# A change to a kernel

A Trainium2 kernel in raw Bass. Each change is traced through the code before it is run; then its result is given, and at the end why.

## The inputs

From the reference program:

~~~python
kernel_name = 'mk_metaformer_d2_conv_nchw768_r4_e2e7c2'
~~~

The reference program's inputs, by name, type and shape:

~~~text
x: float32 [16, 192, 16, 16]
L0_conv_Wg: float32 [16, 192, 192]
L0_conv_bg: float32 [16, 192]
L0_ffn_gate_w: float32 [192, 8]
L0_ffn_w_up: float32 [8, 192, 768]
L0_ffn_b_up: float32 [8, 768]
L0_ffn_w_down: float32 [8, 768, 192]
L0_ffn_b_down: float32 [8, 192]
L1_conv_Wq: float32 [192, 192]
L1_conv_Wk: float32 [192, 192]
L1_conv_Wv: float32 [192, 192]
L1_conv_Wb: float32 [192, 12]
L1_conv_Wo: float32 [192, 192]
L1_ffn_Wg: float32 [192, 8]
L1_ffn_W1: float32 [8, 192, 768]
L1_ffn_b1: float32 [8, 768]
L1_ffn_W2: float32 [8, 768, 192]
L1_ffn_b2: float32 [8, 192]
~~~

## The kernel

This version passes the check below. Parts that the changes do not touch are left out, as marked.

~~~python
from contextlib import ExitStack
import concourse.bass as bass
from concourse import mybir
F32 = mybir.dt.float32
I32 = mybir.dt.int32
U32 = mybir.dt.uint32
ALU = mybir.AluOpType
ACT = mybir.ActivationFunctionType
AX_X = mybir.AxisListType.X
P = 128
def spread(ap, axis, n):
    wide = ap.unsqueeze(axis)
    shape = list(wide.shape)
    shape[axis] = n
    return wide.broadcast_to(shape)
def repeat(eng, trips, body):
    body(0)
# ... lines 18 to 23 stand in the diff
    return not isinstance(i, int)
class Order:
    def __init__(self, eng, sem):
        self.eng, self.sem, self.base, self.k, self.it, self.per = eng, sem, 0, 0, 0, 0
    def mark(self, ins):
        ins.then_inc(self.sem, 1)
        self.k += 1
        return ins
    def wait(self):
        self.eng.wait_ge(self.sem, self.it * self.per + (self.base + self.k))
    def trip(self, i, per):
        self.it, self.per, self.k = i, per, 0
    def end_trip(self):
        assert self.k == self.per, f"the body leaves {self.k} marks"
    def leave(self, trips):
        self.base, self.k, self.it, self.per = self.base + self.per * trips, 0, 0, 0
def metaformer(nc, x, conv_w, conv_b, moe_args, delta_args, out, stages=9):
    B, C, H, W = x.shape
    L = H * W
    T = B * L
    NT = T // P
    CK = C // 2
    NG = conv_w.shape[0]
    GS = 4
    E = moe_args[0][0].shape[1]
    FF = moe_args[0][1].shape[2]
    FK = FF // P
    FH = FF // 2
    SLOT_TILES = 2 * NT + E
# ... lines 53 to 55 left out
    with ExitStack() as top:
        def sb(name, shape, dt=F32, ctx=top):
            return ctx.enter_context(nc.sbuf_tensor(name, shape, dt))
        def ps(name, shape, dt=F32, ctx=top):
            return ctx.enter_context(nc.psum_tensor(name, shape, dt))
        def sem(name):
            return top.enter_context(nc.semaphore(name))
# ... lines 63 to 66 left out
        res = sb("res", [P, NT, C])
        ident = sb("ident", [P, P])
        ones = sb("ones", [P, P])
        before = sb("before", [P, P])
# ... lines 71 to 74 left out
        lane_no = sb("lane_no", [P, 1])
        eps = {e: sb(f"eps{n}", [P, 1]) for n, e in enumerate((1e-5, 1e-6))}
        mu_var = sb("mu_var", [P, NT, 2])
        rstd = sb("rstd", [P, NT])
        bn = sb("bn", [P, GS, 6])
        aggr = sb("aggr", [P, GS, 2])
        fence = sb("fence", [P, 1])
        const_pool = sem("const_pool")
        with ExitStack() as c, nc.Block() as block:
            iota_i = sb("iota_i", [P, P], I32, c)
            @block.gpsimd
            def _(pool):
# ... lines 87 to 95 left out
                order.mark(pool.affine_select(out=ident[:], in_=ident[:], compare_op=ALU.not_equal, fill=1.0,
                                              base=0, pattern=[[-1, P]], channel_multiplier=1))
                order.mark(pool.affine_select(out=before[:], in_=before[:], compare_op=ALU.is_gt, fill=0.0,
                                              base=0, pattern=[[1, P]], channel_multiplier=-1))
                for dst, n, step, mult in ((expert_no, E, 1, 0), (tile_no, LISTED, 1, 0), (lane_no, 1, 0, 1)):
                    order.mark(pool.iota(iota_i[:, 0:n], pattern=[[step, n]], base=0, channel_multiplier=mult))
# ... lines 102 to 137 stand in the diff
            best = sb(nm("best"), [P, NT, 1], ctx=ctx)
            pick = sb(nm("pick"), [P, NT, 2, E], ctx=ctx)
            rank = sb(nm("rank"), [P, NT, 2], ctx=ctx)
            prob = sb(nm("prob"), [P, NT, 2], ctx=ctx)
# ... lines 142 to 149 stand in the diff
                idx = sb(nm("idx"), [P, Q, 8], U32, ctx=rc)
                idf = sb(nm("idf"), [P, Q, 2], ctx=rc)
                taken = sb(nm("taken"), [P, Q, E], ctx=rc)
                carry = sb(nm("carry"), [P, Q + 1, E], ctx=rc)
# ... lines 154 to 160 stand in the diff
                tilesi = sb(nm("tilesi"), [P, E], I32, ctx=rc)
                tiles = sb(nm("tiles"), [P, E], ctx=rc)
                upto = sb(nm("upto"), [P, E], ctx=rc)
                base = sb(nm("base"), [P, E], ctx=rc)
                wide = sb(nm("wide"), [P, NT * 2, E], ctx=rc)
                past = sb(nm("past"), [P, LISTED, E], ctx=rc)
                skipped = sb(nm("skipped"), [P, LISTED, E], ctx=rc)
                lf = sb(nm("lf"), [P, 4, LISTED], ctx=rc)
# ... lines 169 to 182 stand in the diff
                        sp.dma_start(gate[:], gate_w.rearrange("(k c) e -> c k e", k=2)).then_inc(gate_in, 16)
# ... lines 184 to 216 stand in the diff
                        act.activation(ex[:], ex[:], ACT.Exp).then_inc(exp_done, 1)
# ... lines 218 to 225 stand in the diff
                                        pool.indirect_dma_start(
                                            expert_rows, bass.IndirectOffsetOnAxis(row[:, u, q, k:k + 1], 0),
                                            xn[:, u, q, :], None).then_inc(scattered[u], 16)
                        repeat(pool, TRIPS, body)
                        pool.wait_ge(pad_ready, 1)
# ... lines 231 to 258 stand in the diff
                                    order.mark(v.max(top8[:, q, :], lg[:, q, :]))
                                order.wait()
                                order.mark(v.tensor_copy(best[:, group, :], top8[:, :, 0:1]))
                                for q in range(Q):
                                    order.mark(v.max_index(idx[:, q, :], top8[:, q, :], lg[:, q, :]))
                                order.wait()
                                order.mark(v.tensor_copy(idf[:], idx[:, :, 0:2]))
                                order.wait()
                                chosen = pick[:, group, :, :]
                                order.mark(v.tensor_tensor(
# ... lines 269 to 275 stand in the diff
                                order.wait()
                                for q in range(Q):
                                    ins = v.tensor_tensor(carry[:, q + 1, :], carry[:, q, :], taken[:, q, :], ALU.add)
                                    ins.then_inc(carried, 1)
                                    v.wait_ge(carried, g * Q + (q + 1))
                                v.nop().then_inc(carry_ready, 1)
# ... lines 282 to 285 left out
                                order.wait()
                                order.mark(v.tensor_reduce(rank[:, group, :], mine[:], AX_X, ALU.add))
                                order.wait()
                                order.mark(v.scalar_tensor_tensor(rowf[:], idf[:], float(REGION), rank[:, group, :],
                                                                  ALU.mult, ALU.add))
                                order.wait()
# ... lines 292 to 298 stand in the diff
                            order.wait()
                        v.tensor_tensor(ex[:], logits[:], best[:].broadcast_to([P, NT, E]),
                                        ALU.subtract).then_inc(exp_in, 1)
# ... lines 302 to 328 left out
                        v.wait_ge(exp_done, 1)
                        step(v.tensor_reduce(den[:], ex[:], AX_X, ALU.add))
                        step(v.reciprocal(den[:], den[:]))
# ... lines 332 to 337 stand in the diff
                h = sb(nm("h"), [P, 2, FF], ctx=tc)
                hT = sb(nm("hT"), [P, 2, FK, P], ctx=tc)
# ... lines 340 to 349 left out
                TRIPS = SLOT_TILES // 2
                rows_of_tiles = expert_rows.rearrange("(t p) c -> t p c", p=P)
                out_tiles = slot_out.rearrange("(t p) c -> t p c", p=P)
                with nc.Block() as block:
                    @block.sync
                    def _(sp):
                        def load(tile, u):
                            r = sp.value_load(listed[0:1, 1, bass.ds(tile, 1)], min_val=0, max_val=E * REGION // P - 1)
                            sp.dma_start(xt[:, u, :], rows_of_tiles[bass.ds(r, 1), :, :].rearrange("t p c -> (t p) c")).then_inc(x_in[u], 16)
                        for u in range(2):
                            load(u, u)
                        def body(i):
                            for u in range(2):
                                sp.wait_ge(xT_psum, i * 2 + (u + 1))
                                load(i * 2 + (u + 2), u)
# ... lines 365 to 368 left out
                    def _(pe):
# ... lines 370 to 421 left out
                        def body(i):
                            for u in range(2):
                                turn(i * 2 + (u + 1), 1 - u)
                                hidden(i * 2 + (u + 1), 1 - u)
                        repeat(act, TRIPS, body)
                    @block.vector
                    def _(v):
# ... lines 429 to 443 left out
                    def _(pool):
                        def body(i):
                            for u in range(2):
                                pool.wait_ge(y_ready, i * 2 + (u + 1))
                                pool.dma_start(out_tiles[bass.ds(i * 2 + u, 1), :, :].rearrange("t p c -> (t p) c"), y[:, u, :]).then_inc(y_out[u], 16)
                        repeat(pool, TRIPS, body)
                        for u in range(2):
# ... lines 451 to 479 stand in the diff
                                v.scalar_tensor_tensor(one(res, i * 4 + u), got[:, u, 0, :], prob[:, at, 0], one(res, i * 4 + u),
                                                       ALU.mult, ALU.add).then_inc(half_added, 1)
# ... lines 482 to 488 stand in the diff
            D = C // NH
            K = 16
            HB = P // (L // K)
            HALVES = B // HB
            HT = NT // HALVES
# ... lines 494 to 500 stand in the diff
            area1 = sb("area1", [P, 2 * K * P * 2 // 2], ctx=ctx)
            tT = area1[0:CK, :].rearrange("c (k t) -> c k t", k=2)
# ... lines 503 to 509 left out
            wqT = sb("wqT", [CK, 2, P, X], ctx=ctx)
            AREA3 = max(4 * 8 * CK + 8 * C, 4 * HB * X + 8 * C + 4 * C + 16 * CK)
            area3 = sb("area3", [P, AREA3], ctx=ctx)
            k_blk = area3[0:CK, 0:4 * 8 * CK].rearrange("c (u k p m) -> c u k p m", u=2, k=2, p=8)
            kq_out = area3[:, 4 * 8 * CK:4 * 8 * CK + 8 * C].rearrange("p (u g c) -> p u g c", u=2, g=4)
            at = 0
# ... lines 516 to 530 left out
            bank = ps("bank", [P, 8, 512], ctx=ctx)
            kq_rows = dram("kq_rows", [HALVES, P // 4, P, C])
# ... lines 533 to 539 stand in the diff
            S = {s: sem(s) for s in names}
            yk_in = [sem(f"yk_in{u}") for u in range(2)]
            uo_out = [sem(f"uo_out{u}") for u in range(2)]
            kk_out = [sem(f"kk_out{u}_") for u in range(2)]
            heads_of = lambda ap: ap.rearrange("p (h d) -> p h d", d=D)
            heads = lambda ap: ap.rearrange("p t (h d) -> p t h d", d=D)
            with nc.Block() as block:
                @block.gpsimd
                def _(pool):
# ... lines 549 to 554 left out
                    pool.affine_select(out=blocks[:], in_=blocks[:], compare_op=ALU.is_ge, fill=0.0, base=D - 1,
                                       pattern=[[D, HC], [0, D]], channel_multiplier=-1).then_inc(S["d_blocks"], 1)
                    pool.wait_ge(S["d_blocks"], 1)
                    with pool.Fori(0, HALVES) as hb:
                        for c in range(16):
                            u = c % 2
# ... lines 561 to 566 stand in the diff
                @block.sync
                def _(sp):
# ... lines 569 to 575 left out
                    with sp.Fori(0, HALVES) as hb:
# ... lines 577 to 599 left out
                        def load(n, u):
                            for j in range(4):
                                sp.dma_start(yk[32 * j:32 * j + 32, u, :, :],
                                             chunk_in[j, bass.ds(n, 1), :, :, :].rearrange("o x b c -> (o x) b c")).then_inc(yk_in[u], 16)
# ... lines 604 to 626 left out
                def _(pe):
                    pe.wait_ge(S["d_weights"], 16 * 5)
                    with pe.Fori(0, HALVES) as hb:
# ... lines 630 to 649 left out
                        for t in range(K):
                            if t < 2:
                                pe.wait_ge(S["beta_copied"], hb * K + K)
                            else:
                                pe.wait_ge(S["kq_copied"], hb * K + (t - 1))
                            for x in range(2):
                                for k in range(2):
                                    lo = (1 - x) * C + k * CK
                                    last = pe.transpose(bank[0:CK, 6 + t % 2, (2 * x + k) * P:(2 * x + k + 1) * P], qkv[:, t, lo:lo + CK], ident[:])
# ... lines 659 to 665 stand in the diff
                                pe.wait_ge(S["kk_copied"], hb * 8 + (c // 2 - 1))
                            for g in range(2):
                                for j in range(4):
# ... lines 669 to 721 left out
                def _(act):
                    with act.Fori(0, HALVES) as hb:
# ... lines 724 to 752 left out
                        with act.Fori(0, NCH // 2) as i:
                            for u in range(2):
                                act.wait_ge(S["half_open"], hb + 1)
                                act.wait_ge(S["wq_free"], hb * (NCH + 2) + (i * 2 + (u + 1)))
                                act.activation(wq_n[:, u, :, :, :], wqT[:].rearrange("c k (b n) x -> c k b n x", n=NCH)[:, :, :, bass.ds(i * 2 + u, 1), :].rearrange("c k b o x -> c k b (o x)"),
                                               ACT.Copy).then_inc(S["wq_ready"], 1)
# ... lines 759 to 770 stand in the diff
                        v.wait_ge(S["half_open"], hb + 1)
                        for g in range(4):
# ... lines 773 to 793 left out
                        v.tensor_tensor(heads(qkv[:, :, 0:2 * C]), heads(qkv[:, :, 0:2 * C]), spread(ss[:], 3, D), ALU.mult).then_inc(S["norms"], 1)
                        v.wait_ge(S["gates"], hb + 1)
                        v.wait_ge(S["norms"], hb * 2 + 2)
                        order.mark(v.tensor_tensor(heads(z[:, :, 0, :]), heads(qkv[:, :, 2 * C:3 * C]), spread(beta[:], 3, D), ALU.mult))
                        order.mark(v.tensor_tensor(heads(z[:, :, 1, :]), heads(qkv[:, :, C:2 * C]), spread(beta[:], 3, D), ALU.mult))
                        for c in range(16):
                            u = c % 2
                            v.wait_ge(S["kq_copied"], hb * K + K)
# ... lines 802 to 810 stand in the diff
                            for f in range(2):
                                pr = tmp[:, 0:C * i].rearrange("p (h x j) -> p h x j", h=NH, x=D)
# ... lines 813 to 826 left out
                        def chunks(i):
                            for u in range(2):
# ... lines 829 to 831 left out
                                for s in range(2):
                                    at = slice(64 * s, 64 * s + 64)
# ... lines 834 to 853 left out
                        v.nop().then_inc(S["o_ready"], 1)
                        for j in range(HT):
                            v.wait_ge(S["y_psum_d"], hb * HT + (j + 1))
# ... lines 857 to 864 stand in the diff
                eng.dma_start(w1[0:CK, k, :, :], up[:, k * CK:(k + 1) * CK, :].rearrange("e c f -> c e f")).then_inc(done, 16)
            eng.dma_start(w1[CK:CK + 1, 0, :, :], b_up.rearrange("(o e) f -> o e f", o=1)).then_inc(done, 16)
            for k in range(FK):
                eng.dma_start(w2[:, k, :, :], down[:, k * P:(k + 1) * P, :].rearrange("e p d -> p e d")).then_inc(done, 16)
            eng.dma_start(b2[:].rearrange("p e c -> p (e c)"), b_down.rearrange("e d -> (e d)").partition_broadcast(P)).then_inc(done, 16)
        LOADS = 16 * (2 + 1 + FK + 1)
        with ExitStack() as m0:
            w1 = sb("w1_0", [CK + 1, 2, E, FF], ctx=m0)
            w2 = sb("w2_0", [P, FK, E, C], ctx=m0)
            b2 = sb("b2_0", [P, E, C], ctx=m0)
            w_in = sem("w_in0")
            with ExitStack() as a:
                xc = sb("xc", [CK, 2, T], ctx=a)
                xn = sb("xn", [CK, 2, T], ctx=a)
                BLK = 512
                NB = T // BLK
                GRP = 4
# ... lines 882 to 885 left out
                bias = sb("bias", [CK, 2, NG], ctx=a)
# ... lines 887 to 891 left out
                with ExitStack() as s1:
                    ps_mean = ps("ps_mean", [CK, GRP, BLK], ctx=s1)
                    ps_var = ps("ps_var", [CK, GRP, BLK], ctx=s1)
                    with nc.Block() as block:
                        @block.sync
                        def _(sp):
                            for b in range(0, B, 4):
                                for k in range(2):
                                    sp.dma_start(xc[:, k, b * L:(b + 4) * L].rearrange("c (b l) -> c b l", b=4),
                                                 x[b:b + 4, k * CK:(k + 1) * CK, :, :].rearrange("b c h w -> c b (h w)")).then_inc(x_in, 16)
                            with nc.allow_non_contiguous_dma("a small bias"):
                                for k in range(2):
                                    sp.dma_start(bias[:, k, :], conv_b[:, k * CK:(k + 1) * CK].rearrange("g c -> c g")).then_inc(bias_in, 16)
# ... lines 905 to 950 left out
                with ExitStack() as s2:
# ... lines 952 to 956 left out
                    with nc.Block() as block:
                        @block.sync
                        def _(sp):
                            def body(i):
                                for j in range(GS):
                                    u = j % 2
                                    if later(i) or j >= 2:
                                        sp.wait_ge(wT_psum, i * GS + (j - 1))
                                    sp.dma_start(w_raw[:, u, :, :], conv_w[bass.ds(i * GS + j, 1), :, :].rearrange("o (k p) c -> p (o k) c", k=2)).then_inc(w_raw_in[u], 16)
                            repeat(sp, GS, body)
# ... lines 967 to 992 left out
                        def _(act):
                            def body(i):
                                for j in range(GS):
                                    act.wait_ge(wT_psum, i * GS + (j + 1))
                                    if later(i) or j >= 2:
                                        act.wait_ge(conv_psum, i * GS + (j - 1))
                                    act.activation(w_T[:, j % 2, :, :], ps_w[:, j % 2, 0:2 * C].rearrange("c (k o) -> c k o", k=2), ACT.Copy).then_inc(wT_ready, 1)
                            repeat(act, GS, body)
                        @block.vector
                        def _(v):
                            v.wait_ge(bias_in, 32)
                            def body(i):
                                for j in range(GS):
                                    v.wait_ge(conv_psum, i * GS + (j + 1))
                                    for o in range(2):
                                        v.scalar_tensor_tensor(
                                            places(xc, o, i, j), ps_c[:, j % 2, o * B * 16:(o + 1) * B * 16].rearrange("c (r w) -> c r w", w=W // GS),
                                            bias[:, o, bass.ds(i * GS + j, 1)], places(xc, o, i, j), ALU.add, ALU.add).then_inc(conv_done, 1)
                            repeat(v, GS, body)
                with ExitStack() as s3:
                    ps_t = ps("ps_t", [P, 4, 512], ctx=s3)
                    turned, copied = sem("turned"), sem("copied")
                    with nc.Block() as block:
# ... lines 1016 to 1033 stand in the diff
        if stages >= 4:
            with ExitStack() as m1:
                w1 = sb("w1_1", [CK + 1, 2, E, FF], ctx=m1)
# ... lines 1037 to 1077 stand in the diff
_OUTS = [((16, 192, 16, 16), 'float32')]
def kernel(**inputs):
    import numpy as _np
# ... lines 1081 to 1096 left out
~~~

## The check

Each version is built for the chip and then run in the instruction-level simulator with its race detector on. The run must end, and the outputs must be finite and agree with the reference within bounds. A version can fail by a data race, a semaphore race, a deadlock, NaN or inf, wrong values, a read of memory that it has not written, or a refusal by the build. The simulator fills memory that was never written with NaN and refuses most reads of bytes that still belong to an earlier tile.

## Change 1, to the kernel above

~~~diff
--- before.py
+++ after.py
@@ -18,6 +18,13 @@
     if trips > 1:
         with eng.Fori(1, trips) as i:
             body(i)
+def repeat_to_last(eng, trips, body):
+    body(0, True, trips == 1)
+    if trips > 2:
+        with eng.Fori(1, trips - 1) as i:
+            body(i, False, False)
+    if trips > 1:
+        body(trips - 1, False, True)
 def one(t, i):
     return t[:, bass.ds(i, 1), :].rearrange("p o c -> p (o c)")
 def later(i):
@@ -102,36 +109,38 @@
                     order.wait()
                     order.mark(pool.tensor_copy(dst[:], iota_i[:, 0:n]))
                     order.wait()
-        def token_stats(tag, e):
-            stats_dve, std_ready = sem(f"stats_dve{tag}"), sem(f"std_ready{tag}")
-            with nc.Block() as block:
-                @block.vector
-                def _(v):
-                    order = Order(v, stats_dve)
-                    def body(i):
-                        order.trip(i, 2 * GS + 1)
-                        if later(i):
-                            order.wait()
-                        for u in range(GS):
-                            order.mark(v.bn_stats(bn[:, u, :], one(res, i * GS + u)))
-                        order.wait()
-                        v.tensor_copy(fence[:], lane_no[:])
-                        for u in range(GS):
-                            order.mark(v.bn_aggr(aggr[:, u, :], bn[:, u, :]))
-                        order.wait()
-                        order.mark(v.tensor_copy(mu_var[:, bass.ds(i * GS, GS), :], aggr[:]))
-                        order.end_trip()
-                    repeat(v, NT // GS, body)
-                    order.leave(NT // GS)
-                    v.wait_ge(std_ready, 1)
-                    v.reciprocal(rstd[:], rstd[:])
-                @block.scalar
-                def _(act):
-                    act.wait_ge(stats_dve, (2 * GS + 1) * (NT // GS))
-                    act.activation(rstd[:], mu_var[:, :, 1], ACT.Sqrt, bias=eps[e][:, 0:1]).then_inc(std_ready, 1)
-        def moe(n, act_fn, w1, w2, b2, w_sem, w_full, ctx):
+        STATS_MARKS = 2 * GS + 1
+        dve = sem("dve")
+        stats_ready, std_ready = sem("stats_ready"), sem("std_ready")
+        dve_marked = [0]
+        deviations = [0, 0]
+        def dve_order(v):
+            order = Order(v, dve)
+            order.base = dve_marked[0]
+            return order
+        def dve_leaves(order):
+            dve_marked[0] = order.base + order.k
+        def group_stats(v, order, i):
+            for u in range(GS):
+                order.mark(v.bn_stats(bn[:, u, :], one(res, i * GS + u)))
+            order.wait()
+            v.tensor_copy(fence[:], lane_no[:])
+            for u in range(GS):
+                order.mark(v.bn_aggr(aggr[:, u, :], bn[:, u, :]))
+            order.wait()
+            order.mark(v.tensor_copy(mu_var[:, bass.ds(i * GS, GS), :], aggr[:]))
+        def deviations_act(act, e):
+            deviations[0] += 1
+            act.wait_ge(stats_ready, deviations[0])
+            act.activation(rstd[:], mu_var[:, :, 1], ACT.Sqrt, bias=eps[e][:, 0:1]).then_inc(std_ready, 1)
+        def deviations_dve(v, order):
+            deviations[1] += 1
+            order.wait()
+            v.nop().then_inc(stats_ready, 1)
+            v.wait_ge(std_ready, deviations[1])
+            v.reciprocal(rstd[:], rstd[:])
+        def moe(n, act_fn, w1, w2, b2, w_sem, w_full, ctx, load, next_eps):
             gate_w = moe_args[n][0]
-            token_stats(f"_m{n}", 1e-5)
             nm = lambda s: f"{s}{n}"
             gate = sb(nm("gate"), [CK, 2, E], ctx=ctx)
             logits = sb(nm("logits"), [P, NT, E], ctx=ctx)
@@ -142,8 +151,9 @@
             slot = sb(nm("slot"), [P, NT, 2], U32, ctx=ctx)
             listed = sb(nm("listed"), [P, 2, LISTED], U32, ctx=ctx)
             Q = 4
+            RING = 4
             with ExitStack() as rc:
-                xn = sb(nm("xn"), [P, 2, Q, C], ctx=rc)
+                xn = sb(nm("xn"), [P, RING, Q, C], ctx=rc)
                 xnT = sb(nm("xnT"), [CK, 2, Q, P], ctx=rc)
                 lg = sb(nm("lg"), [P, Q, E], ctx=rc)
                 top8 = sb(nm("top8"), [P, Q, 8], ctx=rc)
@@ -154,7 +164,7 @@
                 place = sb(nm("place"), [P, Q, E], ctx=rc)
                 mine = sb(nm("mine"), [P, Q, 2, E], ctx=rc)
                 rowf = sb(nm("rowf"), [P, Q, 2], ctx=rc)
-                row = sb(nm("row"), [P, 2, Q, 2], U32, ctx=rc)
+                row = sb(nm("row"), [P, RING, Q, 2], U32, ctx=rc)
                 total = sb(nm("total"), [P, E], ctx=rc)
                 padf = sb(nm("padf"), [P, E], ctx=rc)
                 pad = sb(nm("pad"), [P, E], U32, ctx=rc)
@@ -169,14 +179,14 @@
                 ex = sb(nm("ex"), [P, NT, E], ctx=rc)
                 den = sb(nm("den"), [P, NT], ctx=rc)
                 psT = ps(nm("psT"), [CK, 2, Q, P], ctx=rc)
-                psL = ps(nm("psL"), [P, 512], ctx=rc)
+                psL = ps(nm("psL"), [P, 2, 512], ctx=rc)
                 psR = ps(nm("psR"), [P, 512], ctx=rc)
-                (gate_in, dve, xn_ready, xnT_psum, xnT_ready, logits_psum, taken_ready, rank_psum, row_ready,
+                (gate_in, xn_ready, xnT_psum, xnT_ready, logits_psum, taken_ready, rank_psum, row_ready,
                  carry_ready, total_psum, pad_ready, padded, exp_in, exp_done) = [sem(nm(s)) for s in (
-                    "gate_in", "dve", "xn_ready", "xnT_psum", "xnT_ready", "logits_psum", "taken_ready", "rank_psum",
+                    "gate_in", "xn_ready", "xnT_psum", "xnT_ready", "logits_psum", "taken_ready", "rank_psum",
                     "row_ready", "carry_ready", "total_psum", "pad_ready", "padded", "exp_in", "exp_done")]
-                scattered = [sem(nm(f"scattered{u}_")) for u in range(2)]
-                TRIPS = NT // (2 * Q)
+                scattered = [sem(nm(f"scattered{u}_")) for u in range(RING)]
+                TRIPS = NT // (RING * Q)
                 with nc.Block() as block:
                     @block.sync
                     def _(sp):
@@ -184,33 +194,39 @@
                     @block.tensor
                     def _(pe):
                         pe.wait_ge(gate_in, 16)
-                        def body(i):
-                            for u in range(2):
-                                g = i * 2 + u
-                                pe.wait_ge(xn_ready, g * Q + Q)
-                                for q in range(Q):
-                                    for k in range(2):
-                                        last = pe.transpose(psT[:, k, q, :], xn[:, u, q, k * CK:(k + 1) * CK], ident[:])
-                                last.then_inc(xnT_psum, 1)
-                                pe.wait_ge(xnT_ready, g + 1)
-                                for q in range(Q):
-                                    for k in range(2):
-                                        last = pe.matmul(psL[:, q * E:(q + 1) * E], xnT[:, k, q, :], gate[:, k, :],
-                                                         start=k == 0, stop=k == 1)
-                                last.then_inc(logits_psum, 1)
-                                pe.wait_ge(carry_ready, g + 1)
+                        def score(g, u):
+                            pe.wait_ge(xn_ready, g * Q + Q)
+                            for q in range(Q):
+                                for k in range(2):
+                                    last = pe.transpose(psT[:, k, q, :], xn[:, u, q, k * CK:(k + 1) * CK], ident[:])
+                            last.then_inc(xnT_psum, 1)
+                            pe.wait_ge(xnT_ready, g + 1)
+                            for q in range(Q):
+                                for k in range(2):
+                                    last = pe.matmul(psL[:, u % 2, q * E:(q + 1) * E], xnT[:, k, q, :], gate[:, k, :],
+                                                     start=k == 0, stop=k == 1)
+                            last.then_inc(logits_psum, 1)
+                        def body(i, first, last):
+                            for u in range(RING):
+                                g = i * RING + u
+                                if not (last and u == RING - 1):
+                                    score(i * RING + (u + 1), (u + 1) % RING)
+                                pe.wait_ge(carry_ready, i * RING + (u + 1))
                                 pe.matmul(psR[:, 0:Q * E], before[:], taken[:].rearrange("p q e -> p (q e)"),
                                           start=True, stop=False)
                                 pe.matmul(psR[:, 0:Q * E], ones[:], carry[:, 0:Q, :].rearrange("p q e -> p (q e)"),
                                           start=False, stop=True).then_inc(rank_psum, 1)
-                        repeat(pe, TRIPS, body)
-                        pe.wait_ge(row_ready, 2 * TRIPS)
+                        score(0, 0)
+                        repeat_to_last(pe, TRIPS, body)
+                        pe.wait_ge(row_ready, RING * TRIPS)
                         pe.matmul(psR[:, 0:E], ones[:], carry[:, Q, :], start=True, stop=True).then_inc(total_psum, 1)
                     @block.scalar
                     def _(act):
+                        if load:
+                            load(act)
                         def body(i):
-                            for u in range(2):
-                                act.wait_ge(xnT_psum, i * 2 + (u + 1))
+                            for u in range(RING):
+                                act.wait_ge(xnT_psum, i * RING + (u + 1))
                                 act.activation(xnT[:], psT[:], ACT.Copy).then_inc(xnT_ready, 1)
                         repeat(act, TRIPS, body)
                         act.wait_ge(exp_in, 1)
@@ -218,8 +234,8 @@
                     @block.gpsimd
                     def _(pool):
                         def body(i):
-                            for u in range(2):
-                                pool.wait_ge(row_ready, i * 2 + (u + 1))
+                            for u in range(RING):
+                                pool.wait_ge(row_ready, i * RING + (u + 1))
                                 pool.nop(nofuse=True)
                                 for q in range(Q):
                                     for k in range(2):
@@ -231,28 +247,33 @@
                         for e in range(E):
                             pool.indirect_dma_start(expert_rows, bass.IndirectOffsetOnAxis(pad[:, e:e + 1], 0),
                                                     zeros[:], None).then_inc(padded, 16)
-                        for u in range(2):
+                        for u in range(RING):
                             pool.wait_ge(scattered[u], TRIPS * Q * 2 * 16)
                         pool.wait_ge(padded, E * 16)
                     @block.vector
                     def _(v):
-                        order = Order(v, dve)
+                        order = dve_order(v)
                         order.mark(v.memset(carry[:], 0.0))
+                        order.base += 1
                         order.leave(0)
-                        order.base = 1
-                        def body(i):
-                            order.trip(i, 2 * (2 * Q + 11))
-                            for u in range(2):
-                                g = i * 2 + u
-                                if later(i):
-                                    v.wait_ge(scattered[u], i * (Q * 2 * 16))
-                                for q in range(Q):
-                                    at = bass.ds(g * Q + q, 1)
-                                    v.tensor_scalar(xn[:, u, q, :], one(res, g * Q + q), mu_var[:, at, 0], rstd[:, at],
-                                                    ALU.subtract, ALU.mult).then_inc(xn_ready, 1)
+                        def normalise(i, u, first):
+                            at_ring, trip = u % RING, i + u // RING
+                            if u == RING or not first:
+                                v.wait_ge(scattered[at_ring], trip * (Q * 2 * 16))
+                            for q in range(Q):
+                                tile = i * (RING * Q) + (u * Q + q)
+                                at = bass.ds(tile, 1)
+                                v.tensor_scalar(xn[:, at_ring, q, :], one(res, tile), mu_var[:, at, 0], rstd[:, at],
+                                                ALU.subtract, ALU.mult).then_inc(xn_ready, 1)
+                        def body(i, first, last):
+                            order.trip(i, RING * (2 * Q + 11))
+                            for u in range(RING):
+                                g = i * RING + u
+                                if not (last and u == RING - 1):
+                                    normalise(i, u + 1, first)
                                 group = bass.ds(g * Q, Q)
                                 v.wait_ge(logits_psum, g + 1)
-                                order.mark(v.tensor_copy(lg[:], psL[:, 0:Q * E].rearrange("p (q e) -> p q e", q=Q)))
+                                order.mark(v.tensor_copy(lg[:], psL[:, u % 2, 0:Q * E].rearrange("p (q e) -> p q e", q=Q)))
                                 order.wait()
                                 order.mark(v.tensor_copy(logits[:, group, :], lg[:]))
                                 for q in range(Q):
@@ -269,7 +290,7 @@
                                     chosen.rearrange("p q k e -> p (q k) e"), spread(expert_no[:], 1, 2 * Q),
                                     spread(idf[:].rearrange("p q k -> p (q k)"), 2, E), ALU.is_equal))
                                 order.wait()
-                                if later(i) or u:
+                                if not first or u:
                                     v.wait_ge(rank_psum, g)
                                 order.mark(v.tensor_tensor(taken[:], pick[:, group, 0, :], pick[:, group, 1, :], ALU.add))
                                 order.mark(v.tensor_copy(carry[:, 0, :], carry[:, Q, :]))
@@ -292,7 +313,8 @@
                                 v.tensor_copy(row[:, u, :, :], rowf[:]).then_inc(row_ready, 1)
                             order.end_trip()
                         carried = sem(nm("carried"))
-                        repeat(v, TRIPS, body)
+                        normalise(0, 0, True)
+                        repeat_to_last(v, TRIPS, body)
                         order.leave(TRIPS)
                         def step(ins):
                             order.mark(ins)
@@ -332,6 +354,7 @@
                         step(v.tensor_tensor(wide[:].rearrange("p (t k) e -> p t k e", k=2), pick[:], spread(ex[:], 2, 2), ALU.mult))
                         step(v.tensor_reduce(prob[:].rearrange("p t k -> p (t k)"), wide[:], AX_X, ALU.add))
                         step(v.tensor_tensor(prob[:], prob[:], spread(den[:], 2, 2), ALU.mult))
+                        dve_leaves(order)
             with ExitStack() as tc:
                 xt = sb(nm("xt"), [P, 2, C], ctx=tc)
                 xT = sb(nm("xT"), [CK + 1, 2, 2, P], ctx=tc)
@@ -451,29 +474,35 @@
                             pool.wait_ge(y_out[u], 16 * TRIPS)
             with ExitStack() as gc:
                 got = sb(nm("got"), [P, 4, 2, C], ctx=gc)
+                at_idx = sb(nm("at_idx"), [P, 2, 4, 2], U32, ctx=gc)
                 gathered = [sem(nm(f"gathered{u}_")) for u in range(4)]
-                half_added, added = sem(nm("half_added")), sem(nm("added"))
+                half_added, added, idx_set = [sem(nm(s)) for s in ("half_added", "added", "idx_set")]
+                oc = sb(nm("oc"), [CK, 2, 2, L], ctx=gc)
+                ps_o = ps(nm("ps_o"), [CK, 2, 2, L], ctx=gc)
+                if not next_eps:
+                    o_turned, o_copied = sem("o_turned"), sem("o_copied")
+                    o_out = [sem(f"o_out{u}") for u in range(2)]
                 TRIPS = NT // 4
                 with nc.Block() as block:
                     @block.gpsimd
                     def _(pool):
-                        def body(i):
+                        def body(i, first, last):
                             for u in range(4):
-                                if later(i):
+                                if not first:
                                     pool.wait_ge(added, i * 4 + (u - 3))
-                                for k in range(2):
-                                    pool.tensor_copy(at_idx[:, u, k:k + 1], slot[:, bass.ds(i * 4 + u, 1), k]).then_inc(idx_set, 1)
-                                pool.wait_ge(idx_set, i * 8 + (2 * u + 2))
+                                if u == 0:
+                                    pool.tensor_copy(at_idx[:, 0, :, :], slot[:, bass.ds(i * 4, 4), :]).then_inc(idx_set, 1)
+                                    pool.wait_ge(idx_set, i + 1)
                                 pool.nop(nofuse=True)
                                 for k in range(2):
                                     pool.indirect_dma_start(got[:, u, k, :], None, slot_out,
-                                                            bass.IndirectOffsetOnAxis(at_idx[:, u, k:k + 1], 0)).then_inc(gathered[u], 16)
-                        at_idx = sb(nm("at_idx"), [P, 4, 2], U32, ctx=gc)
-                        idx_set = sem(nm("idx_set"))
-                        repeat(pool, TRIPS, body)
+                                                            bass.IndirectOffsetOnAxis(at_idx[:, 0, u, k:k + 1], 0)).then_inc(gathered[u], 16)
+                        repeat_to_last(pool, TRIPS, body)
                     @block.vector
                     def _(v):
+                        order = dve_order(v)
                         def body(i):
+                            order.trip(i, STATS_MARKS)
                             for u in range(4):
                                 at = bass.ds(i * 4 + u, 1)
                                 v.wait_ge(gathered[u], i * 32 + 32)
@@ -482,7 +511,55 @@
                                 v.wait_ge(half_added, i * 4 + (u + 1))
                                 v.scalar_tensor_tensor(one(res, i * 4 + u), got[:, u, 1, :], prob[:, at, 1], one(res, i * 4 + u),
                                                        ALU.mult, ALU.add).then_inc(added, 1)
+                            if next_eps:
+                                if later(i):
+                                    order.wait()
+                                v.wait_ge(added, i * 4 + 4)
+                                group_stats(v, order, i)
                         repeat(v, TRIPS, body)
+                        if next_eps:
+                            order.leave(TRIPS)
+                            deviations_dve(v, order)
+                            dve_leaves(order)
+                    if next_eps:
+                        @block.scalar
+                        def _(act):
+                            deviations_act(act, next_eps)
+                    else:
+                        @block.tensor
+                        def _(pe):
+                            def body(i):
+                                for b in range(2):
+                                    pe.wait_ge(added, i * 4 + (2 * b + 2))
+                                    if later(i):
+                                        pe.wait_ge(o_copied, i * 2 + (b - 1))
+                                    for k in range(2):
+                                        for s in range(2):
+                                            last = pe.transpose(ps_o[:, b, k, s * P:(s + 1) * P],
+                                                                one(res, i * 4 + (2 * b + s))[:, k * CK:(k + 1) * CK], ident[:])
+                                    last.then_inc(o_turned, 1)
+                            repeat(pe, TRIPS, body)
+                        @block.scalar
+                        def _(act):
+                            def body(i):
+                                for b in range(2):
+                                    act.wait_ge(o_turned, i * 2 + (b + 1))
+                                    if later(i):
+                                        act.wait_ge(o_out[b], i * 32)
+                                    act.activation(oc[:, b, :, :], ps_o[:, b, :, :], ACT.Copy).then_inc(o_copied, 1)
+                            repeat(act, TRIPS, body)
+                        @block.sync
+                        def _(sp):
+                            def body(i):
+                                for b in range(2):
+                                    sp.wait_ge(o_copied, i * 2 + (b + 1))
+                                    sp.nop(nofuse=True)
+                                    for k in range(2):
+                                        sp.dma_start(out[bass.ds(i * 2 + b, 1), k * CK:(k + 1) * CK, :, :].rearrange("b c h w -> (b c) (h w)"),
+                                                     oc[:, b, k, :]).then_inc(o_out[b], 16)
+                            repeat(sp, TRIPS, body)
+                            for b in range(2):
+                                sp.wait_ge(o_out[b], 32 * TRIPS)
         def delta(ctx):
             wq, wk, wv, wb, wo = delta_args
             NH = wb.shape[1]
@@ -494,7 +571,6 @@
             HC = NH // 2
             X = K + K
             NCH = L // K
-            token_stats("_d", 1e-6)
             w_all = sb("w_all", [CK, 2, 3 * C + NH], ctx=ctx)
             w_o = sb("w_o", [CK, 2, C], ctx=ctx)
             blocks = sb("blocks", [CK, HC, D], ctx=ctx)
@@ -533,7 +609,7 @@
             yk_rows = dram("yk_rows", [HALVES * P, X, 2 * C])
             uo_rows = dram("uo_rows", [HALVES * P, X, C])
             names = ("d_weights", "d_blocks", "d_pool", "half_open", "t_ready", "t_turned", "t_copied", "proj_psum",
-                     "proj_act", "beta_copied", "squares", "norms", "gates", "d_dve", "kq_turned", "kq_copied", "kblk_dve",
+                     "proj_act", "beta_copied", "squares", "norms", "gates", "kq_turned", "kq_copied", "kblk_dve",
                      "kblk_pool", "kk_psum", "kk_copied", "kp_in", "k_out", "z_ready", "w_turned", "w_copied",
                      "y_copied", "y_out", "s_zero", "s_ready", "wq_ready", "ws_psum", "uo_ready", "s_psum", "uo_in",
                      "o_ready", "o_turned_d", "o_copied_d", "y_psum_d", "y_added", "z_rows", "t_added", "wq_free")
@@ -561,6 +637,9 @@
                             pool.wait_ge(S["kq_copied"], hb * K + K)
                             if c >= 2:
                                 pool.wait_ge(S["kk_psum"], hb * 16 + (c - 1))
+                            if c % 3 == 2:
+                                pool.nop().then_inc(S["kblk_pool"], 1)
+                                continue
                             pool.tensor_tensor(k_blk[:, u, 0, :, :].rearrange("c p (h t) -> c p h t", h=HC),
                                                spread(wqT[:, 0, 8 * c:8 * c + 8, 0:K], 2, HC), spread(blocks[:], 1, 8),
                                                ALU.mult).then_inc(S["kblk_pool"], 1)
@@ -659,7 +738,7 @@
                             last.then_inc(S["kq_turned"], 1)
                         for c in range(16):
                             u = c % 2
-                            pe.wait_ge(S["kblk_dve"], hb * 16 + (c + 1))
+                            pe.wait_ge(S["kblk_dve"], hb * (16 + 5) + (c + 1 + (c + 1) // 3))
                             pe.wait_ge(S["kblk_pool"], hb * 16 + (c + 1))
                             v4 = (c // 2) % 2
                             if c >= 4:
@@ -759,12 +838,13 @@
                         for t in range(K):
                             act.wait_ge(S["o_turned_d"], hb * K + (t + 1))
                             act.activation(oT[:, :, t::K], bank[0:CK, 6 + t % 2, 0:2 * P].rearrange("c (k p) -> c k p", k=2), ACT.Copy).then_inc(S["o_copied_d"], 1)
+                    deviations_act(act, 1e-5)
                 @block.vector
                 def _(v):
-                    order = Order(v, S["d_dve"])
+                    order = dve_order(v)
                     v.nop().then_inc(S["half_open"], 1)
                     with v.Fori(0, HALVES) as hb:
-                        order.trip(hb, 16 + 1 + 2 + 1 + 15 * 5 + 2 + 16 * 5)
+                        order.trip(hb, 16 + 1 + 2 + 1 + 15 * 5 + 2 + 16 * 5 + (HT // GS) * STATS_MARKS)
                         def step(ins):
                             order.mark(ins)
                             order.wait()
@@ -802,9 +882,11 @@
                             v.wait_ge(S["d_blocks"], 1)
                             if c >= 2:
                                 v.wait_ge(S["kk_psum"], hb * 16 + (c - 1))
-                            v.tensor_tensor(k_blk[:, u, 1, :, :].rearrange("c p (h t) -> c p h t", h=HC),
-                                            spread(wqT[:, 1, 8 * c:8 * c + 8, 0:K], 2, HC), spread(blocks[:], 1, 8),
-                                            ALU.mult).then_inc(S["kblk_dve"], 1)
+                            mine = (0, 1) if c % 3 == 2 else (1,)
+                            for k in mine:
+                                v.tensor_tensor(k_blk[:, u, k, :, :].rearrange("c p (h t) -> c p h t", h=HC),
+                                                spread(wqT[:, k, 8 * c:8 * c + 8, 0:K], 2, HC), spread(blocks[:], 1, 8),
+                                                ALU.mult).then_inc(S["kblk_dve"], 1)
                         v.wait_ge(S["kp_in"], hb * 16 + 16)
                         step(v.tensor_tensor(kp[:, 0:K, :, :], kp[:, 0:K, :, :], spread(beta[:], 3, K), ALU.mult))
                         for i in range(1, K):
@@ -857,8 +939,16 @@
                             tile = hb * HT + j
                             v.tensor_tensor(one(res, tile), one(res, tile), bank[:, 4 + j % 2, 0:C], ALU.add).then_inc(S["y_added"], 1)
                         v.wait_ge(S["y_added"], hb * HT + HT)
+                        for g in range(HT // GS):
+                            if g:
+                                order.wait()
+                            group_stats(v, order, hb * (HT // GS) + g)
+                        order.wait()
                         v.nop().then_inc(S["half_open"], 1)
                         order.end_trip()
+                    order.leave(HALVES)
+                    deviations_dve(v, order)
+                    dve_leaves(order)
         def load_experts(eng, n, w1, w2, b2, done):
             _, up, b_up, down, b_down = moe_args[n]
             for k in range(2):
@@ -1016,18 +1106,34 @@
                         @block.tensor
                         def _(pe):
                             for t in range(NT):
-                                if t >= 4:
+                                if t >= GS:
                                     pe.wait_ge(copied, t - 3)
                                 for k in range(2):
                                     last = pe.transpose(ps_t[:, t % 4, k * CK:(k + 1) * CK], xc[:, k, t * P:(t + 1) * P], ident[0:CK, 0:CK])
                                 last.then_inc(turned, 1)
                         @block.vector
                         def _(v):
-                            for t in range(NT):
-                                v.wait_ge(turned, t + 1)
-                                v.tensor_copy(res[:, t, :], ps_t[:, t % 4, 0:C]).then_inc(copied, 1)
+                            order = dve_order(v)
+                            def body(i):
+                                order.trip(i, STATS_MARKS)
+                                v.wait_ge(copied, i * GS + GS)
+                                if later(i):
+                                    order.wait()
+                                group_stats(v, order, i)
+                            repeat(v, NT // GS, body)
+                            order.leave(NT // GS)
+                            deviations_dve(v, order)
+                            dve_leaves(order)
+                        @block.scalar
+                        def _(act):
+                            def body(i):
+                                for u in range(GS):
+                                    act.wait_ge(turned, i * GS + (u + 1))
+                                    act.activation(one(res, i * GS + u), ps_t[:, u, 0:C], ACT.Copy).then_inc(copied, 1)
+                            repeat(act, NT // GS, body)
+                            deviations_act(act, 1e-5)
             if stages >= 2:
-                moe(0, ACT.Gelu, w1, w2, b2, w_in, LOADS, m0)
+                moe(0, ACT.Gelu, w1, w2, b2, w_in, LOADS, m0, None, 1e-6)
         if stages >= 3:
             with ExitStack() as d:
                 delta(d)
@@ -1037,41 +1143,7 @@
                 w2 = sb("w2_1", [P, FK, E, C], ctx=m1)
                 b2 = sb("b2_1", [P, E, C], ctx=m1)
                 w_in = sem("w_in1")
-                with nc.Block() as block:
-                    @block.scalar
-                    def _(act):
-                        load_experts(act, 1, w1, w2, b2, w_in)
-                moe(1, ACT.Relu, w1, w2, b2, w_in, LOADS, m1)
-        with ExitStack() as o:
-            oc = sb("oc", [CK, 2, 2, L], ctx=o)
-            ps_o = ps("ps_o", [CK, 2, 2, L], ctx=o)
-            o_turned, o_copied = sem("o_turned"), sem("o_copied")
-            o_out = [sem(f"o_out{u}") for u in range(2)]
-            with nc.Block() as block:
-                @block.tensor
-                def _(pe):
-                    for b in range(B):
-                        if b >= 2:
-                            pe.wait_ge(o_copied, b - 1)
-                        for k in range(2):
-                            for s in range(2):
-                                last = pe.transpose(ps_o[:, b % 2, k, s * P:(s + 1) * P], res[:, 2 * b + s, k * CK:(k + 1) * CK], ident[:])
-                        last.then_inc(o_turned, 1)
-                @block.vector
-                def _(v):
-                    for b in range(B):
-                        v.wait_ge(o_turned, b + 1)
-                        if b >= 2:
-                            v.wait_ge(o_out[b % 2], 32 * (b // 2))
-                        v.tensor_copy(oc[:, b % 2, :, :], ps_o[:, b % 2, :, :]).then_inc(o_copied, 1)
-                @block.sync
-                def _(sp):
-                    for b in range(B):
-                        sp.wait_ge(o_copied, b + 1)
-                        for k in range(2):
-                            sp.dma_start(out[b, k * CK:(k + 1) * CK, :, :].rearrange("c h w -> c (h w)"), oc[:, b % 2, k, :]).then_inc(o_out[b % 2], 16)
-                    for u in range(2):
-                        sp.wait_ge(o_out[u], 32 * (B // 2))
+                moe(1, ACT.Relu, w1, w2, b2, w_in, LOADS, m1, lambda eng: load_experts(eng, 1, w1, w2, b2, w_in), None)
 _INS = ['x', 'L0_conv_Wg', 'L0_conv_bg', 'L0_ffn_gate_w', 'L0_ffn_w_up', 'L0_ffn_b_up', 'L0_ffn_w_down', 'L0_ffn_b_down',
         'L1_conv_Wq', 'L1_conv_Wk', 'L1_conv_Wv', 'L1_conv_Wb', 'L1_conv_Wo', 'L1_ffn_Wg', 'L1_ffn_W1', 'L1_ffn_b1',
         'L1_ffn_W2', 'L1_ffn_b2']
~~~

### Trace

1. Hunks in order.
   - `repeat_to_last` is added: bodies with `first` and `last`.
   - `token_stats` becomes `group_stats`, `deviations_act` and `deviations_dve`, on one shared `dve` semaphore plus `stats_ready` and `std_ready`.
   - Routing: `xn` and `row` get 4 ring slots, `psL` two banks, and `scattered` four semaphores. PE scores one group ahead.
   - `load(act)` moves the second expert load into routing.
   - Gather: `at_idx` becomes `[P, 2, 4, 2]`, filled once a trip. Stats or output turning join this block.
   - Delta: `kblk` work is shared out anew, and stats are taken per half.
   - Conv tail: ScalarE copies into `res`. The final output block goes away.

2. Shared `dve` counts. The conv tail has NT = 16·256/128 = 32, so 8 trips of 4+4+1 = 9 marks, and `leave(8)` gives base 72. `deviations_dve` waits for 72, then its nop raises `stats_ready` to 1. In moe 0 the memset mark makes k = 1; `order.base += 1` and `leave(0)` give 73 with k = 0. Each trip has 4·(2·4+11) = 76 marks, twice the old 38 for twice as many groups. `dve_leaves` carries base + k forward. Delta adds (16/4)·9 = 36 marks to `per`, matching four calls of `group_stats` per half. The counts agree.

3. Statistics order. In the conv tail `v.wait_ge(copied, i * GS + GS)` covers all four tiles of a group. `ps_t` slot t%4 is rewritten after `copied` reaches t-3, so tile t-4 has been read. There `bn` and `aggr` are reused only after `order.wait()` at k = 0. The eps values run 1e-5, 1e-6, 1e-5, in the order moe 0, delta, moe 1, and `std_ready` is awaited at 1, 2, 3. Nothing is left open here.

4. Routing ring. TRIPS = 32/16 = 2, so `repeat_to_last` runs `body(0, True, False)` and `body(1, False, True)`; there is no middle trip. Could slot 0 be rewritten early? At trip 0, u = 3, `normalise(0, 4, True)` waits `scattered[0]` for 1·128, which is all eight scatters of group 0. At trip 1, slots 1 to 3 wait for 128 each. `row[:, u]` is written after the same waits. The last `u == RING - 1` normalises nothing, and PE skips the matching score. These rewrites are ordered.

5. Routing, PE against VectorE. `score(g+1)` writes `psL` bank (u+1)%2 while VectorE reads bank u%2. Bank u%2 is next written by `score(g+2)`, after `carry_ready` reached g+1, which VectorE raises after its read of `psL` and a wait. `xnT` is rewritten by ScalarE after `xnT_psum`, raised by transposes issued after the previous matmuls; the Trainium skill's TensorE page states that matmuls start and complete in program order. Could it deadlock? PE's `score(1)` needs `normalise(0, 1)`, which VectorE issues before it waits for `logits_psum` 1, and `score(0)` came before both. No cycle.

6. `load(act)`. The five expert DMAs use `w_in`, and the FFN block receives the same semaphore and total. The tiles are entered before `moe(1, ...)`. The FFN lines that wait are left out. Growth of `xn` is 6 KiB per partition.

7. Gather indices. The filling lines are `if u == 0:` with `pool.tensor_copy(at_idx[:, 0, :, :], slot[:, bass.ds(i * 4, 4), :]).then_inc(idx_set, 1)` and `pool.wait_ge(idx_set, i + 1)`. The reader is `bass.IndirectOffsetOnAxis(at_idx[:, 0, u, k:k + 1], 0)`. The wait before the fill is `pool.wait_ge(added, i * 4 + (u - 3))`. Trip 0 fills once with no earlier reader. Trip 1, u = 0, waits for `added` ≥ 1: only tile 0 is finished. The copy then writes all four index pairs. Are the gathers of tiles 1, 2 and 3 known to be finished with their indices? `added` ≥ 1 follows from `gathered[0]` ≥ 32 alone. `gathered[1]` to `gathered[3]` enter only through `added` 2, 3, 4, awaited by Pool at u = 1, 2, 3, after the copy. The middle trip i = 4 waits for 13, tile 12, while tiles 13 to 15 may be in flight; the last, i = 7, waits for 25, with tiles 26 to 28 of the count open. The second index slot in the tile's shape is never addressed.

8. Correction to step 7: at i = 7 the tiles are 24 to 27 of the previous trip; `added` ≥ 25 covers tile 24, and 25 to 27 are open. The finding stands. Does Pool's program order close it? The replaced code used `at_idx[:, u]` refilled after `added` covered that same u's gather, so it needed no such order. The Trainium skill's GPSIMD page says consecutive Pool instructions are no barrier between the Q7 cores, and that a pair of cores generates descriptors for a DMA. A core serving other partitions may therefore run the copy while descriptors are still built from the old indices. No semaphore orders the index read of gathers 1 to 3 against the overwrite. This is a write after an unfinished read, in moe 0 already, at the second trip. If the indirect DMA's offsets were taken fully at issue, it would be harmless; no printed line says so.

9. Gather tail. Stats wait for `added` i·4+4, so `res` is final. Output: PE waits for `added` i·4+2b+2; image 2i+b uses tiles 4i+2b+s. `ps_o` and `oc` slot b are guarded by `o_copied` 2i+b-1 and `o_out[b]` 32i. Each b slice of `ps_o` is 2·256·4 = 2 KiB, one bank. The indexing agrees.

10. `kblk` sharing. c%3 == 2 holds for 2, 5, 8, 11, 14: VectorE adds 16+5 = 21 per half, and PE's c + 1 + (c+1)//3 gives 4 at c = 2 and 21 at c = 15. The counts fit. On Pool, c = 2 runs `pool.nop().then_inc(S["kblk_pool"], 1)` behind the tensor_tensor of c = 1, with `kk_psum` ≥ 1 awaited, which covers only c = 0. The Trainium skill's PSUM page says a nop's increment is no completion signal, so PE's wait for 2 at c = 1 could be met by the nop. A second possible hazard, later in the run.

11. Ranking. Steps 2 to 6 and 9 close. The index overwrite of step 7 is in every trip after the first and comes before delta, so it is expected to be met first as an unordered access to `at_idx`; step 10 would follow as a semaphore question. The doubt is whether offset reads count until the gather completes. The forecast is a data race on `at_idx`.

Verdict before the run: it fails with a data race (chance of passing: 27 in 100).

### Result

The version was refused by the build.

~~~text
AssertionError: a register-held lhsT / LDWEIGHTS address is not supported with float32 operands
  line 529, in moe: @block.tensor
  line 541, in _: repeat(pe, TRIPS, body)
  line 20, in repeat: body(i)
  line 538, in body: last = pe.transpose(ps_o[:, b, k, s * P:(s + 1) * P],
~~~

## Why change 1 failed

Another version passed the same check. Against the failing version (the hunks that bear on the fault; 5 others are left out):

~~~diff
--- before.py
+++ after.py
@@ -528,17 +530,15 @@
                     else:
                         @block.tensor
                         def _(pe):
-                            def body(i):
-                                for b in range(2):
-                                    pe.wait_ge(added, i * 4 + (2 * b + 2))
-                                    if later(i):
-                                        pe.wait_ge(o_copied, i * 2 + (b - 1))
-                                    for k in range(2):
-                                        for s in range(2):
-                                            last = pe.transpose(ps_o[:, b, k, s * P:(s + 1) * P],
-                                                                one(res, i * 4 + (2 * b + s))[:, k * CK:(k + 1) * CK], ident[:])
-                                    last.then_inc(o_turned, 1)
-                            repeat(pe, TRIPS, body)
+                            for b in range(B):
+                                pe.wait_ge(added, 2 * b + 2)
+                                if b >= 2:
+                                    pe.wait_ge(o_copied, b - 1)
+                                for k in range(2):
+                                    for s in range(2):
+                                        last = pe.transpose(ps_o[:, b % 2, k, s * P:(s + 1) * P],
+                                                            res[:, 2 * b + s, k * CK:(k + 1) * CK], ident[:])
+                                last.then_inc(o_turned, 1)
                         @block.scalar
                         def _(act):
                             def body(i):
~~~

The rule comes from the message: "a register-held lhsT / LDWEIGHTS address is not supported with float32 operands". In `moe(1, ..., None)`, `next_eps` is false, so the new `@block.tensor` is built. It calls `repeat(pe, TRIPS, body)`. With NT = 32, TRIPS is 8: `body(0)` has integer addresses and is accepted, then `eng.Fori(1, trips)` passes a register `i`. The frame `in repeat: body(i)` shows that this second call failed.

There `pe.transpose` takes `one(res, i * 4 + (2 * b + s))`, and `one` slices `t[:, bass.ds(i, 1), :]`. The Trainium skill's TensorE page gives `out = in.T @ identity` for a transpose and `lhsT.T @ rhs` for a matmul, so the `res` slice is lhsT. `res` defaults to F32, while `ident[:]` and `ps_o[:, b, ...]` are static.

The removed output block ran `for b in range(B)` with `res[:, 2 * b + s, ...]`, an integer address. The repair restores that loop inside the gather block, which cures the fault: every stationary address is fixed at build. Since `pe.wait_ge(added, 2 * b + 2)` equals the old `i * 4 + (2 * b + 2)` for image 2i+b, the order of events is kept.

On a chip. The build refuses this version, so no program exists and nothing reaches a chip.

The trace in hindsight. Step 9 went wrong. It checked `added`, `o_copied`, banks and tile numbers of the new transposes, closed with "The indexing agrees", and never asked whether `one(res, ...)` under `Fori` is a legal stationary operand. The removed loop had integers, and the printed PE transposes elsewhere (`xn[:, u, q, ...]`, `qkv[:, t, ...]`, `xc[:, k, t * P:...]`) index their inputs by Python integers. That contrast marked the new operand as unproven; the refusal itself is a builder rule.

Step 11 ranked run-time hazards first, though a refusal precedes any run. Step 6's "five expert DMAs" is wrong: the count is 4 + FK, and FK = 768 // 128 = 6 makes it ten.

Steps 7 and 8 (`at_idx` overwritten at `u == 0`) and step 10 (`pool.nop()` on `kblk_pool`) are not run. What the passing version does at those lines is not printed, so this pair of versions neither confirms nor refutes the two hazards.

To carry over. When float32 PE transposes or matmuls move from a Python loop into `Fori`, check whether the stationary operand's address, which for a transpose is its input, becomes register-held.
